# A change to a kernel

A Trainium2 kernel in raw Bass. Each change is traced through the code before it is run; then its result is given, and at the end why.

## The inputs

From the reference program:

~~~python
kernel_name = 'mk_prb_d1_jaxref_r8_9fa11b'
~~~

The reference program's inputs, by name, type and shape:

~~~text
L0_attn_x: float32 [32, 256, 128]
L0_attn_Wq: float32 [128, 128]
L0_attn_Wk: float32 [32, 128]
L0_attn_Wv: float32 [32, 128]
L0_attn_Wg: float32 [32, 128]
L0_attn_Wo: float32 [128, 128]
L0_attn_q_gain: float32 [16]
L0_attn_lambda_param: float32 [16]
L0_ffn_Wg: float32 [128, 8]
L0_ffn_W1: float32 [8, 128, 256]
L0_ffn_b1: float32 [8, 256]
L0_ffn_W2: float32 [8, 256, 128]
L0_ffn_b2: float32 [8, 128]
~~~

## The kernel

This version passes the check below. Parts that the changes do not touch are left out, as marked.

~~~python
import math
from contextlib import ExitStack
import numpy as np
import concourse.bass as bass
from concourse import mybir
F32 = mybir.dt.float32
F16 = mybir.dt.float16
BF16 = mybir.dt.bfloat16
I32 = mybir.dt.int32
U32 = mybir.dt.uint32
ALU = mybir.AluOpType
ACT = mybir.ActivationFunctionType
AX = mybir.AxisListType
P = 128
NB, S, D = 32, 256, 128
T = S // P
H, KVH = 16, 4
HD = D // H
HALF = HD // 2
REP = H // KVH
KV = KVH * HD
GF = KVH * 2
NE, HID = 8, 256
HC = HID // P
NPROJ = D + 3 * KV + NE
QKH = H + KVH
UNITS = 12
UW = 1024
RING = 4
LN_EPS = 1e-5
RMS_EPS = float(np.finfo(np.float32).eps)
SCALE = 1.0 / math.sqrt(HALF)
EXP_BIT = 1 << 23
F16_TOP = 14
TINY_MAX = 2.0 ** -40
RSQRT_MAGIC = 0x5F3759DF
GAIN_LIMIT = 8.0
GAIN_TINY = 1e-20
NEG = -1.0e30
NEWTON = 3 * 3
def steps(**counts):
    return dict(zip(counts, (int(n) for n in np.cumsum(list(counts.values())))))
STAT = steps(STATS=T, VAR_IN=1 + T, VAR=1)
TOPS = steps(TOP=T, LDIFF=1, INDEX=T, TOPF=1, HOT=1)
PREP = steps(SQUARES=1, SUMS=1, MS=1, RMS_GUESS=3, RMS_INV=NEWTON, RG=1, XR=1, ROT=3, KF=1, K_HIGH=1, KP=1, QF=T,
             Q_HIGH=1, QP=1, DEN=2, GATE0=2, GATE1=1)
STAT_STEPS, TOP_STEPS, PREP_STEPS = STAT["VAR"], TOPS["HOT"], PREP["GATE1"]
TAIL_STEPS = 1
FIRST_SETUP = 39
SCALES = steps(PEAKS=2, ONES=1, PEAK=1, DIAG=1, BOUND=1, HIDDEN=1, FLOOR=1, EXPONENT=1, UP=2, DOWN=1)
SMALL = 11 * 16
EXPERTS = 2 * 16
UNIT = []
for _f in range(2):
    for _g in range(0, KVH, 2):
        UNIT += [(_f, 0, ((_g, (0, 1)), (_g + 1, (2, 3)))), (_f, 0, ((_g, (2, 3)), (_g + 1, (0, 1)))),
                 (_f, 1, ((_g, (0, 1, 2, 3)), (_g + 1, (0, 1, 2, 3))))]
assert len(UNIT) == UNITS
SIZES = (4, 6, 11, 11)
NG = len(SIZES)
BATCH0 = [sum(SIZES[:g]) for g in range(NG + 1)]
GROUP_OF = [g for g in range(NG) for _ in range(SIZES[g])]
GROUP_TILES = [2 * n * S // P + NE - 1 for n in SIZES]
TILE0 = [sum(GROUP_TILES[:g]) for g in range(NG + 1)]
TILE_GROUP = [g for g in range(NG) for _ in range(GROUP_TILES[g])]
TILES = TILE0[NG]
MOST_TILES = max(GROUP_TILES)
MOST = T * max(SIZES)
NT = NB * T
WR = 6
YR = 4
YG = 4
AHEAD = 4
ROWS = [(2 * b + 1, 2 * b + 2) for b in range(10)] + [(b,) for b in range(21, 26)] + [(26, 27), (28, 29), (30, 31)]
ROWS += [()] * (NB + 1 - len(ROWS))
assert [n for rows in ROWS for n in rows] == list(range(1, NB))
PROJ = 14
XR = 16
COUNT_SLOT = [next(b for b in range(NB) if BATCH0[g + 1] - 1 in ROWS[b]) for g in range(NG)]
TILE_UNIT = 42
X_UNIT = {TILE_UNIT + 2 * j: j for j in range(TILES)}
IN_UNIT = {TILE_UNIT + 2 * j + 1: j for j in range(TILES)}
OUT_UNIT = {TILE_UNIT + 2 * j + 3: j for j in range(TILES)}
assert max(OUT_UNIT) < NB * UNITS
GATHER = {9: (0, 1, 2, 3), 14: (4,), 15: (5,), 16: (6,), 17: (7,), 18: (8,), 19: (9,), 21: (10, 11, 12), 22: (13, 14),
          23: (15, 16), 24: (17, 18), 25: (19, 20), 30: tuple(range(21, NB))}
COMBINE = {10: (0,), 11: (1,), 12: (2,), 13: (3,), 15: (4,), 16: (5,), 17: (6,), 18: (7,), 19: (8,), 20: (9,),
           22: (10, 11), 23: (12, 13), 24: (14, 15), 25: (16, 17), 26: (18, 19), 27: (20,),
           30: (21, 22, 23, 24), 31: (25, 26, 27, 28)}
COMBINE_LAST = (29, 30, 31)
for table in (GATHER, COMBINE):
    assert [n for b in sorted(table) for n in table[b]] == list(range(NB))[:None if table is GATHER else -len(COMBINE_LAST)]
BIAS2 = 4 * HID
PACK = BIAS2 + 2 * D
ROUNDS = 12
ROUTE = steps(UP=1, TILE_COUNT=1, PADDED=1, SCAN1=1, SCAN2=1, SCAN3=1, START=1, SLOT_OF=1, PICKED=1, POS=1, POS_INT=1,
              COMPARED=1, COUNTED=1, TABLE=1)
ROUTE_STEPS = ROUTE["TABLE"]
LAST = NB - 1
def misc_steps(b, u):
    rows = ROWS[b]
    turns = {0: ("pv_t", b - 1), 3: ("a_t", b - 1), 4: ("attn_out", b - 1)} if b > 0 else {}
    for n, first in zip(rows, (1, 5)):
        turns[first], turns[first + 1] = ("xn_t", n), ("proj", n)
    if b < LAST:
        turns[7], turns[8] = ("k_t", b + 1), ("q_t", b + 1)
    if b in COUNT_SLOT:
        turns[10] = ("ranks", COUNT_SLOT.index(b))
    return [turns[u]] if u in turns else []
TURNS = [("xn_t", 0), ("proj", 0), ("k_t", 0), ("q_t", 0)]
TURNS += [turn for b in range(NB) for u in range(UNITS) for turn in misc_steps(b, u)]
TURNS += [("pv_t", LAST), ("a_t", LAST), ("attn_out", LAST)]
TURN = {turn: n for n, turn in enumerate(TURNS)}
def at(n, per, k):
    return per * n + k
def pair(b):
    return b % 2
X_LOADS = [(0, 1), (1, 4), (4, 10), (10, 16), (16, 24), (24, 32)]
X_LOAD_OF = [i for i, (n0, n1) in enumerate(X_LOADS) for _ in range(n0, n1)]
W_FREE = NB - 2 * NE
def need(eng, signal, value):
    if not isinstance(value, int) or value > 0:
        eng.wait_ge(signal, value)
def moe_attention_kernel(nc, x, w_proj, wo_a, wo_b, gain, lam_col, w1, b1, w2, b2, cos_t, sin_t, gf_mask, ident, causal_neg, out):
    ctx = ExitStack()
    with ctx:
        def sb(name, shape, dt=F32):
            return ctx.enter_context(nc.sbuf_tensor(name, shape, dt))
        def pb(name, shape, dt=F32):
            return ctx.enter_context(nc.psum_tensor(name, shape, dt))
        def sem(name):
            return ctx.enter_context(nc.semaphore(name))
# ... lines 133 to 157 left out
        id16 = sb("id16", [P, P], F16)
        idb = sb("idb", [P, P], BF16)
        neg32 = sb("neg32", [P, P])
        negb = sb("negb", [P, P], BF16)
        gain_sb = sb("gain_sb", [P, H])
        gabs = sb("gabs", [P, H])
# ... lines 164 to 194 left out
        kT = sb("kT", [P, S], F16)
        kpad = [sb(f"kpad{i}", [P, 2, S], F16) for i in range(2)]
        egate = sb("egate", [P, T, KV])
        gden = sb("gden", [P, T, KV])
# ... lines 199 to 208 left out
        tri = sb("tri", [P, P], BF16)
        ones_b = sb("ones_b", [P, P], BF16)
        zeros_h = sb("zeros_h", [P, 2 * D], F16)
        ranks = sb("ranks", [P, (MOST + 1) * NE])
        count_i = sb("count_i", [P, NE], I32)
        tiles_i = sb("tiles_i", [P, NE], I32)
        scan = [sb(f"scan{i}", [P, 4 + NE]) for i in range(3)]
        ends = sb("ends", [P, NE])
        begins = sb("begins", [P, NE])
        slot_of = sb("slot_of", [P, MOST, NE])
        picked = sb("picked", [P, 2, MOST, NE])
        pos = sb("pos", [P, 2, MOST])
        pos_i = sb("pos_i", [P, 2, NT], U32)
        gate = sb("gate", [P, 2, NT])
        tile_row = sb("tile_row", [1, 7 * NE])
        below = sb("below", [1, MOST_TILES, NE])
        owner = sb("owner", [1, MOST_TILES])
        owner_i = sb("owner_i", [1, TILES], I32)
        probs = [sb(f"probs{i}", [P, UW]) for i in range(RING)]
        xg = [sb(f"xg{i}", [P, 2 * D], F16) for i in range(WR)]
        xgT = [sb(f"xgT{i}", [P, 2 * P], F16) for i in range(2)]
        hh = [sb(f"hh{i}", [P, HC, P], F16) for i in range(2)]
        hl = [sb(f"hl{i}", [P, HC, P], F16) for i in range(2)]
        y_sb = [sb(f"y_sb{i}", [P, D]) for i in range(YR)]
        yg = [sb(f"yg{i}", [P, T, 2, D]) for i in range(YG)]
        partial = sb("partial", [P, NB, T * D])
        w1_sb, w2_sb = partial[:, NB - 2 * NE:NB - NE, :], partial[:, NB - NE:, :]
        pvs = sb("pvs", [P, 2, S])
        pinv = sb("pinv", [P, 64])
        an = sb("an", [P, T, D])
        aT = sb("aT", [P, S])
        nmax = sb("nmax", [P, T, 32])
        nmaxT = sb("nmaxT", [P, S])
        credits = sb("credits", [P, 16])
        hold = sb("hold", [P, 1])
        sbank = [pb(f"sbank{i}", [P, UW]) for i in range(2)]
        pvbank = pb("pvbank", [P, 2, S])
        hbank = pb("hbank", [P, 512])
        ybank = pb("ybank", [P, 512])
        h_of = hbank[:, 0:HID].rearrange("p (c s) -> p c s", c=HC)
        y_of = ybank[:, 0:D]
        x_of = ybank[:, :].bitcast(F16)[:, 512:512 + 2 * P]
        x_slots = [nc.dram_tensor(f"x_slots{g}", (GROUP_TILES[g] * P, 2 * D), F16).ap() for g in range(NG)]
        y_slots = [nc.dram_tensor(f"y_slots{g}", (GROUP_TILES[g] * P, D), F32).ap() for g in range(NG)]
        b1_dram = nc.dram_tensor("b1_dram", (NE * HC, P), F32).ap()
        misc = pb("misc", [P, 512])
        misc16 = misc[:, :].bitcast(F16)
        def vw_view(p, kb, c0, c1):
            flat = vw[p][:, kb * 256:kb * 256 + 288].rearrange("p (g x) -> p g x", g=KVH)
            return flat[:, :, 0:64].rearrange("p g (f y) -> p g f y", f=2)[:, :, :, c0:c1]
        weights_in = sem("weights_in")
        w1_in = sem("w1_in")
        w1_psum = sem("w1_psum")
        b1_psum = sem("b1_psum")
        b1_turned = sem("b1_turned")
        b1_stored = sem("b1_stored")
        experts_in = sem("experts_in")
        x_in = [sem(f"x_in{i}") for i in range(len(X_LOADS))]
        out_stored = sem("out_stored")
        setup = sem("setup")
        zeros_ready = sem("zeros_ready")
        stat_step = sem("stat_step")
        ln_rstd = sem("ln_rstd")
        xn_step = sem("xn_step")
        split_step = sem("split_step")
        top_step = sem("top_step")
        prep_step = sem("prep_step")
        tail_step = sem("tail_step")
        prep_exp = sem("prep_exp")
        v_ready = sem("v_ready")
        k_ready = sem("k_ready")
        xnT_psum = sem("xnT_psum")
        proj_psum = sem("proj_psum")
        qT_psum = sem("qT_psum")
        kT_psum = sem("kT_psum")
        pvT_psum = sem("pvT_psum")
        aT_psum = sem("aT_psum")
        attn_psum = sem("attn_psum")
        ranks_psum = sem("ranks_psum")
        misc_evacuated = sem("misc_evacuated")
        scores_ready = sem("scores_ready")
        probs_ready = sem("probs_ready")
        pv_done = sem("pv_done")
        pv_evacuated = sem("pv_evacuated")
        h_psum = sem("h_psum")
        relu_done = sem("relu_done")
        hl_done = sem("hl_done")
        xT_psum = sem("xT_psum")
        xT_done = sem("xT_done")
        y_psum = sem("y_psum")
        y_evacuated = sem("y_evacuated")
        tile_in = [sem(f"tile_in{i}") for i in range(WR)]
        y_stored = [sem(f"y_stored{i}") for i in range(YR)]
        hot_ready = sem("hot_ready")
        route_step = sem("route_step")
        x_scattered = [sem(f"x_scattered{g}") for g in range(NG)]
        x_zeroed = [sem(f"x_zeroed{g}") for g in range(NG)]
        load_begun = sem("load_begun")
        scatter_begun = sem("scatter_begun")
        gather_begun = sem("gather_begun")
        y_gathered = [sem(f"y_gathered{i}") for i in range(YG)]
        w1_shifted = sem("w1_shifted")
        scale_step = sem("scale_step")
        peak_psum = sem("peak_psum")
        w_high = sem("w_high")
        w_scaled = sem("w_scaled")
        w_split = sem("w_split")
        comb_step = sem("comb_step")
        comb_done = sem("comb_done")
        max_psum = sem("max_psum")
        max_read = sem("max_read")
        block = ctx.enter_context(nc.Block())
        @block.sync
        def _(sp):
            def load_x(i):
                n0, n1 = X_LOADS[i]
                sp.dma_start(partial[:, n0:n1, :].rearrange("p n (t d) -> p n t d", t=T),
                             x[n0:n1].rearrange("n (t p) d -> p n t d", p=P)).then_inc(x_in[i], 16)
            def zero(g):
                sp.dma_start(x_slots[g].rearrange("(j p) c -> p j c", p=P),
                             zeros_h[:].unsqueeze(1).to_broadcast([P, GROUP_TILES[g], 2 * D])).then_inc(x_zeroed[g], 16)
            def load(j):
                g, r = TILE_GROUP[j], j % WR
                if j == TILE0[g]:
                    sp.wait_ge(route_step, at(g, ROUTE_STEPS, ROUTE["TABLE"]))
                    sp.wait_ge(x_scattered[g], 2 * T * SIZES[g] * 16)
                need(sp, y_evacuated, j - WR + 1)
                sp.sem_inc(load_begun, 1)
                e = sp.value_load(owner_i[0:1, j:j + 1], min_val=0, max_val=NE - 1)
                o = (j - TILE0[g]) * P
                sp.dma_start(xg[r][:], x_slots[g][o:o + P, :]).then_inc(tile_in[r], 16)
                sp.dma_start(wst[r][:].bitcast(I32).unsqueeze(1), wpack[:].bitcast(I32)[:, bass.ds(e, 1), :]).then_inc(tile_in[r], 16)
            def store_y(j):
                g = TILE_GROUP[j]
                o = (j - TILE0[g]) * P
                sp.wait_ge(y_evacuated, j + 1)
                sp.dma_start(y_slots[g][o:o + P, :], y_sb[j % YR][:]).then_inc(y_stored[j % YR], 16)
            def store(n):
                sp.wait_ge(comb_done, n + 1)
                sp.dma_start(out[n].rearrange("(t p) d -> p t d", p=P),
                             partial[:, n, :].rearrange("p (t d) -> p t d", t=T)).then_inc(out_stored, 16)
            load_x(0)
            for dst, src in ((wproj_sb[:], w_proj), (id32[:], ident), (gain_sb[:], gain), (cos_sb[:], cos_t),
                             (sin_sb[:], sin_t), (gfm_sb[:], gf_mask), (neg32[:], causal_neg),
                             (woa_sb[:], wo_a), (wob_sb[:], wo_b), (lamc[:], lam_col), (b1_sb[:], b1)):
                sp.dma_start(dst, src).then_inc(weights_in, 16)
            sp.dma_start(w1_raw, w1).then_inc(w1_in, 16)
            load_x(1)
            load_x(2)
            sp.wait_ge(b1_turned, 1)
            sp.dma_start(b1_dram, b1_rows[:]).then_inc(b1_stored, 16)
            sp.wait_ge(b1_stored, 16)
            sp.dma_start(w1_sb[P - 1:P], b1_dram.rearrange("(e c) p -> e (c p)", c=HC).unsqueeze(0)).then_inc(experts_in, 16)
            sp.dma_start(w2_sb, w2.rearrange("p e c d -> p e (c d)")).then_inc(experts_in, 16)
            sp.dma_start(wpack[:, :, BIAS2:PACK].bitcast(F32), b2.unsqueeze(0).to_broadcast([P, NE, D])).then_inc(w_split, 16)
            sp.wait_ge(zeros_ready, 1)
            zero(0)
            load_x(3)
            zero(1)
            sp.wait_ge(w_split, 16 + 2)
            load_x(4)
            load_x(5)
            for b in range(NB):
                if b > 0:
                    for n in COMBINE.get(b - 1, ()):
                        store(n)
                for u in range(UNITS):
                    j = X_UNIT.get(b * UNITS + u)
                    if j is None:
                        continue
                    if j == 0:
                        for ahead in range(AHEAD):
                            load(ahead)
                        zero(2)
                    if j == 5:
                        zero(3)
                    if j > 0:
                        store_y(j - 1)
                    if j + AHEAD < TILES:
                        load(j + AHEAD)
                    if j == TILES - 1:
                        store_y(j)
            for n in COMBINE[LAST] + COMBINE_LAST:
                store(n)
            sp.wait_ge(out_stored, 16 * NB)
        @block.tensor
        def _(pe):
            def xn_transposes(b):
                pe.wait_ge(misc_evacuated, TURN["xn_t", b] + 1)
                pe.wait_ge(xn_step, at(b, T, T))
                for t in range(T):
                    last = pe.transpose(misc[:, t * P:(t + 1) * P], xn[pair(b)][:, t, :], id32[:])
                last.then_inc(xnT_psum, 1)
            def projection(b):
                pe.wait_ge(misc_evacuated, TURN["proj", b] + 1)
                for t in range(T):
                    last = pe.matmul(misc[:, t * NPROJ:(t + 1) * NPROJ], xnT[:, t * P:(t + 1) * P],
                                     wproj_sb[:], start=True, stop=True)
                last.then_inc(proj_psum, 1)
            def q_transposes(b):
                pe.wait_ge(misc_evacuated, TURN["q_t", b] + 1)
                pe.wait_ge(prep_step, at(b, PREP_STEPS, PREP["QP"]))
                for r in range(REP):
                    for t in range(T):
                        o = (r * T + t) * P
                        last = pe.transpose(misc16[:, o:o + P], qp[:, t, r].rearrange("p a b c -> p (a b c)"), id16[:])
                last.then_inc(qT_psum, 1)
            def k_transposes(b):
                pe.wait_ge(misc_evacuated, TURN["k_t", b] + 1)
                pe.wait_ge(prep_step, at(b, PREP_STEPS, PREP["KP"]))
                for t in range(T):
                    last = pe.transpose(misc16[:, t * P:(t + 1) * P], kp[:, t].rearrange("p a b c -> p (a b c)"), id16[:])
                last.then_inc(kT_psum, 1)
            def rank_sums(g):
                pe.wait_ge(misc_evacuated, TURN["ranks", g] + 1)
                pe.wait_ge(hot_ready, at(g, 1, 1))
                gt = T * SIZES[g]
                pe.matmul(misc[:, 0:gt * NE], tri[:], hot2[:, 0:gt * NE], start=True, stop=False, skip_group_check=True)
                for t in range(gt):
                    later = gt - t
                    last = pe.matmul(misc[:, (t + 1) * NE:(gt + 1) * NE].rearrange("p (n e) -> p n e", e=NE), ones_b[:],
                                     hot2[:, t * NE:(t + 1) * NE].unsqueeze(1).to_broadcast([P, later, NE]),
                                     start=False, stop=(t == gt - 1), skip_group_check=True)
                last.then_inc(ranks_psum, 1)
            def pv_transposes(b):
                pe.wait_ge(misc_evacuated, TURN["pv_t", b] + 1)
                pe.wait_ge(pv_evacuated, at(b, 1, 2))
                for t in range(T):
                    for f in range(2):
                        o = (t * 2 + f) * P
                        last = pe.transpose(misc[:, o:o + P], pvs[:, f, t * P:(t + 1) * P], id32[:])
                last.then_inc(pvT_psum, 1)
            def a_transposes(b):
                pe.wait_ge(misc_evacuated, TURN["a_t", b] + 1)
                for t in range(T):
                    last = pe.transpose(misc[:, t * P:(t + 1) * P], an[:, t, :], id32[:])
                last.then_inc(aT_psum, 1)
            def attention_out(b):
                pe.wait_ge(misc_evacuated, TURN["attn_out", b] + 1)
                for t in range(T):
                    last = pe.matmul(misc[:, t * P:(t + 1) * P], aT[:, t * P:(t + 1) * P], wo_sb[:], start=True, stop=True)
                last.then_inc(attn_psum, 1)
            def score_unit(b, u, general):
                f, kb, parts = UNIT[u]
                bank = sbank[u % 2]
                w = S // (kb + 1)
                for n, (g, heads) in enumerate(parts):
                    o = bank[:, n * 512:(n + 1) * 512].rearrange("p (r q) -> p r q", q=w)[:, :, 0:P]
                    pe.matmul(o, negb[:], idb[:].unsqueeze(1).to_broadcast([P, len(heads), P]), start=True, stop=False,
                              skip_group_check=True)
                for n, (g, heads) in enumerate(parts):
                    strip = slice(32 * g, 32 * g + 32)
                    rhs = qT[pair(b)][strip, heads[0]:heads[-1] + 1, kb * P:S]
                    o = bank[:, n * 512:(n + 1) * 512]
                    last = pe.matmul(o, kpad[pair(b)][strip, f, kb * P:(kb + 1) * P], rhs, start=False, stop=not general,
                                     skip_group_check=True)
                for n, (g, heads) in enumerate(parts):
                    o = bank[:, n * 512:(n + 1) * 512]
                    if general:
                        for j, r in enumerate(heads):
                            hh = (2 * g + f) * REP + r
                            last = pe.matmul(o[:, j * w:(j + 1) * w], id32[:, hh:hh + 1].to_broadcast([P, P]),
                                             nmaxT[:, kb * P:S], start=False, stop=True, skip_group_check=True)
                last.then_inc(scores_ready, 1)
            def scores(b, u, general):
                pe.wait_ge(probs_ready, at(b, UNITS, u + 1))
                if u == 0:
                    pe.wait_ge(misc_evacuated, TURN["q_t", b] + 2)
                    pe.wait_ge(k_ready, at(b, 2, 2))
                score_unit(b, u, general)
            def exact_maxima(b, current):
                pe.wait_ge(misc_evacuated, TURN["q_t", b] + 2)
                pe.wait_ge(k_ready, at(b, 2, 2))
                if current is not None:
                    pe.wait_ge(probs_ready, at(current, UNITS, UNITS + 1))
                for n in range(ROUNDS):
                    pe.wait_ge(max_read, at(b, ROUNDS + 1, n + 1))
                    t, gfs = (0, (2 * n, 2 * n + 1)) if n < 4 else (1, (n - 4,))
                    w = (t + 1) * P
                    for j, gf in enumerate(gfs):
                        for r in range(REP):
                            o = sbank[0][:, (j * REP + r) * w:(j * REP + r + 1) * w]
                            strip = slice(32 * (gf // 2), 32 * (gf // 2) + 32)
                            pe.matmul(o, qT[pair(b)][strip, r, t * P:(t + 1) * P], kpad[pair(b)][strip, gf % 2, 0:w],
                                      start=True, stop=False, skip_group_check=True)
                            last = pe.matmul(o[:, t * P:w], idb[:], negb[:], start=False, stop=True,
                                             skip_group_check=True)
                    last.then_inc(max_psum, 1)
                pe.wait_ge(max_read, at(b, ROUNDS + 1, ROUNDS + 1))
                for t in range(T):
                    last = pe.transpose(sbank[0][0:32, t * P:(t + 1) * P], nmax[:, t, :], id32[:])
                last.then_inc(max_psum, 1)
                pe.wait_ge(max_read, at(b, ROUNDS + 1, ROUNDS + 2))
            def values(b, u):
                f, kb, parts = UNIT[u]
                pe.wait_ge(probs_ready, at(b, UNITS, u + 3))
                if u == 0:
                    pe.wait_ge(v_ready, at(b, 2, 2))
                    pe.wait_ge(pv_evacuated, at(b, 1, 1))
                first = u % (UNITS // 2) == 0
                for n, (g, heads) in enumerate(parts):
                    gf = 2 * g + f
                    for j, r in enumerate(heads):
                        w = S // (kb + 1)
                        rhs = probs[u % RING][:, n * 512 + j * w:n * 512 + (j + 1) * w]
                        last = pe.matmul(pvbank[32 * r:32 * r + 32, f, kb * P:S],
                                         vw[pair(b)][:, (kb * GF + gf) * 32:(kb * GF + gf + 1) * 32], rhs,
                                         start=first, stop=(n == 1 and parts[0][0] == KVH - 2 and kb == 1),
                                         skip_group_check=True)
                last.then_inc(pv_done, 1)
            def tile_x(j):
                r = j % WR
                pe.wait_ge(tile_in[r], 32 * (j // WR + 1))
                need(pe, y_evacuated, j - 1)
                for n in range(2):
                    last = pe.transpose(x_of[:, n * P:(n + 1) * P], xg[r][:, n * D:(n + 1) * D], id16[:])
                last.then_inc(xT_psum, 1)
            def tile_in_h(j):
                r = j % WR
                pe.wait_ge(xT_done, j + 1)
                need(pe, hl_done, j)
                xh, xl = xgT[j % 2][:, 0:P], xgT[j % 2][:, P:2 * P]
                for c in range(HC):
                    o = h_of[:, c, :]
                    high, low = (wst[r][:, n * HID + c * P:n * HID + (c + 1) * P] for n in (0, 1))
                    pe.matmul(o, low, xh, start=True, stop=False)
                    pe.matmul(o, high, xh, start=False, stop=False)
                    last = pe.matmul(o, high, xl, start=False, stop=True)
                last.then_inc(h_psum, 1)
            def tile_out(j):
                r = j % WR
                pe.wait_ge(hl_done, j + 1)
                if j < TILES - 1:
                    pe.wait_ge(xT_done, j + 2)
                else:
                    pe.wait_ge(y_evacuated, j)
                for c in range(HC):
                    high, low = (wst[r][:, n * HID + c * P:n * HID + (c + 1) * P] for n in (2, 3))
                    pe.matmul(y_of, hh[j % 2][:, c, :], high, start=(c == 0), stop=False)
                    pe.matmul(y_of, hh[j % 2][:, c, :], low, start=False, stop=False)
                    last = pe.matmul(y_of, hl[j % 2][:, c, :], high, start=False, stop=(c == HC - 1))
                last.then_inc(y_psum, 1)
            def tiles(unit):
                if unit in X_UNIT:
                    tile_x(X_UNIT[unit])
                if unit in OUT_UNIT:
                    tile_out(OUT_UNIT[unit])
                if unit in IN_UNIT:
                    tile_in_h(IN_UNIT[unit])
            def weight_scales(b, u):
                if (b, u) == (1, 1):
                    pe.wait_ge(scale_step, SCALES["ONES"])
                    pe.transpose(hbank[0:2, 0:P], peak[:], id32[:]).then_inc(peak_psum, 1)
                if (b, u) == (1, 3):
                    pe.wait_ge(scale_step, SCALES["DIAG"])
                    pe.matmul(hbank[:, 256:258], ones2[:], peak_diag[:], start=True, stop=True).then_inc(peak_psum, 1)
            def seq(b, general):
                for u in range(UNITS):
                    if u < UNITS - 1:
                        scores(b, u + 1, general)
                    elif b < LAST:
                        if general:
                            exact_maxima(b + 1, b)
                        scores(b + 1, 0, general)
                    tiles(b * UNITS + u)
                    weight_scales(b, u)
                    for step, n in misc_steps(b, u):
# ... lines 576 to 586 left out
            for n in range(4):
                last = pe.matmul(sbank[n // 2][:, n % 2 * 512:(n % 2 + 1) * 512], less_last[:],
                                 w1_raw[:, 2 * n:2 * n + 2, :].rearrange("p e h -> p (e h)"), start=True, stop=True)
            last.then_inc(w1_psum, 1)
            misc_work["k_t"](0)
            misc_work["q_t"](0)
            def all_sequences(general):
                pe.wait_ge(w1_shifted, 2)
                if general:
                    exact_maxima(0, None)
                scores(0, 0, general)
                for b in range(NB):
                    seq(b, general)
            with pe.If(general_path):
                all_sequences(True)
            with pe.Else():
                all_sequences(False)
            for step in ("pv_t", "a_t", "attn_out"):
                misc_work[step](LAST)
        @block.scalar
        def _(act):
            def exps(b, u, general):
                act.wait_ge(pv_done, at(b, UNITS, u + 1))
                act.wait_ge(scores_ready, at(b, UNITS, u + 1))
                f, kb, parts = UNIT[u]
                dst, src = probs[u % RING], sbank[u % 2]
                if general:
                    w = S // (kb + 1)
                    for n, (g, heads) in enumerate(parts):
                        for j, r in enumerate(heads):
                            a, h = n * 512 + j * w, g * REP + r
                            last = nc.scalar.activation(dst[:, a:a + w], src[:, a:a + w], ACT.Exp,
# ... lines 619 to 622 left out
            def x_copy(j):
                act.wait_ge(xT_psum, j + 1)
                need(act, h_psum, j - 1)
                nc.scalar.activation(xgT[j % 2][:], x_of, ACT.Copy).then_inc(xT_done, 1)
            def relu(j):
                act.wait_ge(h_psum, j + 1)
                need(act, y_psum, j - 1)
                nc.scalar.activation(hh[j % 2][:], h_of, ACT.Relu).then_inc(relu_done, 1)
            def prep_exps(b):
                act.wait_ge(top_step, at(b, TOP_STEPS, TOPS["LDIFF"]))
                if b > 0:
                    act.wait_ge(prep_step, at(b - 1, PREP_STEPS, PREP["GATE1"]))
                nc.scalar.activation(egate[:], proj[b % PROJ][:, :, D + 2 * KV:D + 3 * KV], ACT.Exp, scale=-1.0)
                nc.scalar.activation(eldiff[:], ldiff[:, b, :], ACT.Exp).then_inc(prep_exp, 1)
            def weights_high(b, u):
                if b != 1 or u not in (6, 7, 8, 9):
                    return
                act.wait_ge(scale_step, SCALES["DOWN"])
                n, half = divmod(u - 6, 2)
                es = slice(half * NE // 2, (half + 1) * NE // 2)
                w, scale = ((w1_sb, up[:, 2:3]), (w2_sb, up[:, 1:2]))[n]
                nc.scalar.activation(wpack[:, es, 2 * n * HID:(2 * n + 1) * HID], w[:, es, :], ACT.Copy, scale=scale)\
                  .then_inc(w_high, 1)
            def seq(b, general):
                for u in range(UNITS):
                    exps(b, u, general)
                    unit = b * UNITS + u
                    if unit in X_UNIT:
                        x_copy(X_UNIT[unit])
                    if unit in IN_UNIT:
                        relu(IN_UNIT[unit])
                    if u == 3 and b < LAST:
                        prep_exps(b + 1)
                    weights_high(b, u)
# ... lines 657 to 664 left out
            with act.If(general_path):
                for b in range(NB):
                    seq(b, True)
            with act.Else():
                for b in range(NB):
                    seq(b, False)
        @block.gpsimd
        def _(pool):
            def layer_rstd(n):
                pool.wait_ge(stat_step, at(n, STAT_STEPS, STAT["VAR"]))
                nc.gpsimd.tensor_tensor(rstd[:, n % 4], vare[:, n % 4], mhalf[:], ALU.pow).then_inc(ln_rstd, 1)
            def scatter(n):
                g = GROUP_OF[n]
                if n == BATCH0[g]:
                    pool.wait_ge(route_step, at(g, ROUTE_STEPS, ROUTE["POS_INT"]))
                    pool.wait_ge(x_zeroed[g], 16)
                pool.wait_ge(split_step, at(n, 2, 2))
                pool.sem_inc(scatter_begun, 1)
                for t in range(T):
                    for k in range(2):
                        c = n * T + t
                        pool.indirect_dma_start(x_slots[g], bass.IndirectOffsetOnAxis(ap=pos_i[:, k, c:c + 1], axis=0),
                                                xhl[:, n % XR, t, :], None).then_inc(x_scattered[g], 16)
# ... lines 688 to 725 left out
        def _(dve):
# ... lines 727 to 729 left out
            dve.tensor_copy(id16[:], id32[:]).then_inc(setup, 1)
            dve.tensor_copy(idb[:], id32[:]).then_inc(setup, 1)
            dve.tensor_copy(negb[:], neg32[:]).then_inc(setup, 1)
            for j in range(NE):
                dve.memset(iota8[:, j:j + 1], float(j)).then_inc(setup, 1)
# ... lines 735 to 737 left out
            for p in range(2):
                for kb in range(2):
                    dve.memset(vw_view(p, kb, HALF, HALF + 1), 1.0).then_inc(setup, 1)
            dve.tensor_scalar(gtmp[:], gain_sb[:], -1.0, None, ALU.mult).then_inc(setup, 1)
            dve.wait_ge(setup, 20)
# ... lines 743 to 771 left out
            def ln_stats(n):
                rows = partial[:, n, :].rearrange("p (t d) -> p t d", t=T)
                dve.wait_ge(x_in[X_LOAD_OF[n]], 16)
                for t in range(T):
                    dve.bn_stats(stats[:, t, :], rows[:, t, :]).then_inc(stat_step, 1)
                dve.wait_ge(stat_step, at(n, STAT_STEPS, STAT["STATS"]))
                dve.memset(hold[:], 0.0).then_inc(stat_step, 1)
                for t in range(T):
                    dve.bn_aggr(mv[:, n % 4, t, :], stats[:, t, :]).then_inc(stat_step, 1)
                dve.wait_ge(stat_step, at(n, STAT_STEPS, STAT["VAR_IN"]))
                dve.tensor_scalar(vare[:, n % 4, :], mv[:, n % 4, :, 1], LN_EPS, None, ALU.add).then_inc(stat_step, 1)
# ... lines 783 to 796 left out
            def ln_apply(n):
                rows = partial[:, n, :].rearrange("p (t d) -> p t d", t=T)
                dve.wait_ge(ln_rstd, at(n, 1, 1))
                for t in range(T):
                    dve.tensor_scalar(xn[pair(n)][:, t, :], rows[:, t, :], mv[:, n % 4, t, 0:1], rstd[:, n % 4, t:t + 1],
                                      ALU.subtract, ALU.mult).then_inc(xn_step, 1)
            def xnT_evacuate(n):
                dve.wait_ge(xnT_psum, at(n, 1, 1))
                dve.tensor_copy(xnT[:], misc[:, 0:S]).then_inc(misc_evacuated, 1)
            def xn_split(n):
                if n >= XR:
                    g = GROUP_OF[n - XR]
                    dve.wait_ge(x_scattered[g], 2 * T * SIZES[g] * 16)
                dve.wait_ge(xn_step, at(n, T, T))
                rows = xn[pair(n)][:, :, 0:D - 1]
                high, low = xhl[:, n % XR, :, 0:D - 1], xhl[:, n % XR, :, D:2 * D - 1]
                dve.tensor_copy(high, rows).then_inc(split_step, 1)
                dve.wait_ge(split_step, at(n, 2, 1))
                dve.tensor_tensor(low, rows, high, ALU.subtract).then_inc(split_step, 1)
            def merge_hot(g):
                dve.wait_ge(top_step, at(BATCH0[g + 1], TOP_STEPS, 0))
                t0, t1 = T * BATCH0[g], T * BATCH0[g + 1]
                dve.tensor_tensor(hot2[:, 0:(t1 - t0) * NE], hot[:, 0, t0:t1].rearrange("p t e -> p (t e)"),
                                  hot[:, 1, t0:t1].rearrange("p t e -> p (t e)"), ALU.add).then_inc(hot_ready, 1)
            def take_ranks(g):
                n = (T * SIZES[g] + 1) * NE
                dve.wait_ge(ranks_psum, at(g, 1, 1))
                dve.tensor_copy(ranks[:, 0:n], misc[:, 0:n]).then_inc(misc_evacuated, 1)
            def route(g):
                def after_step(name):
                    dve.wait_ge(route_step, at(g, ROUTE_STEPS, ROUTE[name]))
# ... lines 828 to 843 left out
                dve.tensor_tensor(slot_of[:, 0:gt], ranks[:, 0:gt * NE].rearrange("p (t e) -> p t e", e=NE),
                                  begins[:].unsqueeze(1).to_broadcast([P, gt, NE]), ALU.add).then_inc(route_step, 1)
                after_step("SLOT_OF")
                for k in range(2):
# ... lines 848 to 855 left out
            def tile_table(g):
                n = GROUP_TILES[g]
                wide = [1, n, NE]
                dve.tensor_tensor(below[:, 0:n], ends[0:1, :].unsqueeze(1).to_broadcast(wide),
                                  tile_row[:, 0:n].unsqueeze(2).to_broadcast(wide), ALU.is_le).then_inc(route_step, 1)
                dve.wait_ge(route_step, at(g, ROUTE_STEPS, ROUTE["COMPARED"]))
                dve.tensor_reduce(owner[:, 0:n], below[:, 0:n], AX.X, ALU.add).then_inc(route_step, 1)
                dve.wait_ge(route_step, at(g, ROUTE_STEPS, ROUTE["COUNTED"]))
                dve.tensor_scalar(owner_i[:, TILE0[g]:TILE0[g + 1]], owner[:, 0:n], float(NE - 1), None, ALU.min).then_inc(route_step, 1)
            def proj_evacuate(n):
                dve.wait_ge(proj_psum, at(n, 1, 1))
                dve.tensor_copy(proj[n % PROJ][:].rearrange("p t n -> p (t n)"), misc[:, 0:T * NPROJ]).then_inc(misc_evacuated, 1)
            def choose(n):
# ... lines 869 to 878 left out
                dve.wait_ge(top_step, at(n, TOP_STEPS, TOPS["TOPF"]))
                dve.tensor_tensor(hot[:, :, n * T:n * T + T, :], iota8[:].unsqueeze(1).unsqueeze(1).to_broadcast([P, 2, T, NE]),
                                  topf[:].rearrange("p t j -> p j t").unsqueeze(3).to_broadcast([P, 2, T, NE]),
                                  ALU.is_equal).then_inc(top_step, 1)
            def squares(b):
                dve.wait_ge(misc_evacuated, TURN["proj", b] + 2)
                qk = proj[b % PROJ][:, :, 0:QKH * HD]
                dve.tensor_tensor(sq[:], qk, qk, ALU.mult).then_inc(prep_step, 1)
                dve.wait_ge(prep_step, at(b, PREP_STEPS, PREP["SQUARES"]))
                dve.tensor_reduce(ms[:], sq[:].rearrange("p t (h e) -> p (t h) e", e=HD), AX.X, ALU.add).then_inc(prep_step, 1)
                dve.wait_ge(prep_step, at(b, PREP_STEPS, PREP["SUMS"]))
                dve.tensor_scalar(ms[:], ms[:], 1.0 / HD, RMS_EPS, ALU.mult, ALU.add).then_inc(prep_step, 1)
            def head_rms(b):
                dve.wait_ge(prep_step, at(b, PREP_STEPS, PREP["MS"]))
                rsqrt(b, rinv[:], ms[:], rt0[:], rt1[:], PREP["MS"])
            def gates(b):
# ... lines 895 to 897 left out
                dve.wait_ge(prep_step, at(b, PREP_STEPS, PREP["DEN"]))
                two = slice(b * T, b * T + T)
                dve.reciprocal(gate[:, 0, two], wden[:]).then_inc(prep_step, 1)
                dve.reciprocal(gsig[:], gden[:]).then_inc(prep_step, 1)
                dve.wait_ge(prep_step, at(b, PREP_STEPS, PREP["GATE0"]))
                dve.tensor_tensor(gate[:, 1, two], gate[:, 0, two], eldiff[:], ALU.mult).then_inc(prep_step, 1)
                for kb in range(2):
                    v = proj[b % PROJ][:, kb, D + KV:D + 2 * KV].rearrange("p (g f d) -> p g f d", g=KVH, f=2)
                    s = gsig[:, kb, :].rearrange("p (g f d) -> p g f d", g=KVH, f=2)
                    dve.tensor_tensor(vw_view(pair(b), kb, 0, HALF), v, s, ALU.mult).then_inc(v_ready, 1)
            def rotate(b):
                dve.wait_ge(prep_step, at(b, PREP_STEPS, PREP["RMS_INV"]))
                dve.tensor_tensor(rg[:], rinv[:], qmul[:].rearrange("p t h -> p (t h)"), ALU.mult).then_inc(prep_step, 1)
                dve.wait_ge(prep_step, at(b, PREP_STEPS, PREP["RG"]))
                qk = proj[b % PROJ][:, :, 0:QKH * HD].rearrange("p t (h e) -> p t h e", e=HD)
                rgb = rg[:].rearrange("p (t h) -> p t h", t=T).unsqueeze(3).to_broadcast([P, T, QKH, HD])
                dve.tensor_tensor(xr[:], qk, rgb, ALU.mult).then_inc(prep_step, 1)
                dve.wait_ge(prep_step, at(b, PREP_STEPS, PREP["XR"]))
                cosb = cos_sb[:].unsqueeze(2).to_broadcast([P, T, QKH, HD])
                dve.tensor_tensor(ra[:], xr[:], cosb, ALU.mult).then_inc(prep_step, 1)
                for f in range(2):
                    sinb = sin_sb[:, :, f * HALF:(f + 1) * HALF].unsqueeze(2).to_broadcast([P, T, QKH, HALF])
                    dve.tensor_tensor(rb[:, :, :, f * HALF:(f + 1) * HALF],
                                                xr[:, :, :, (1 - f) * HALF:(2 - f) * HALF], sinb, ALU.mult).then_inc(prep_step, 1)
                dve.wait_ge(prep_step, at(b, PREP_STEPS, PREP["ROT"]))
                dve.tensor_tensor(kf[:], ra[:, :, H:QKH, :], rb[:, :, H:QKH, :], ALU.add).then_inc(prep_step, 1)
            def k_parts(b):
                k4 = kf[:].rearrange("p t g (f d) -> p (t g f) d", f=2).unsqueeze(2).to_broadcast([P, T * GF, 2, HALF])
                kv = kp[:].rearrange("p t a (s z) d -> p (t a) s z d", s=2)
                kh, kl = kv[:, :, :, 0, :], kv[:, :, :, 1, :]
                dve.wait_ge(prep_step, at(b, PREP_STEPS, PREP["KF"]))
                dve.tensor_copy(kh, k4).then_inc(prep_step, 1)
                dve.wait_ge(prep_step, at(b, PREP_STEPS, PREP["K_HIGH"]))
                dve.tensor_tensor(kl, k4, kh, ALU.subtract).then_inc(prep_step, 1)
            def q_parts(b):
                for t in range(T):
                    qa, qb = (a[:, t, 0:H, :].rearrange("p (g r) e -> p g r e", g=KVH) for a in (ra, rb))
                    dve.tensor_tensor(qf[:, t].rearrange("p r g e -> p g r e"), qa, qb, ALU.add).then_inc(prep_step, 1)
                n = T * REP * GF
                q4 = qf[:].rearrange("p t r g (f d) -> p (t r g f) d", f=2).unsqueeze(2).to_broadcast([P, n, 2, HALF])
                qv = qp[:].rearrange("p t r a s d -> p (t r a) s d")
                dve.wait_ge(prep_step, at(b, PREP_STEPS, PREP["QF"]))
                dve.tensor_copy(qv[:, :, 0:2, :], q4).then_inc(prep_step, 1)
                dve.wait_ge(prep_step, at(b, PREP_STEPS, PREP["Q_HIGH"]))
                dve.tensor_tensor(qv[:, :, 2:4, :], q4, qv[:, :, 0:2, :], ALU.subtract).then_inc(prep_step, 1)
            def qT_evacuate(b):
                dve.wait_ge(qT_psum, at(b, 1, 1))
                dve.tensor_copy(qT[pair(b)][:].rearrange("p r s -> p (r s)"), misc16[:, 0:REP * S]).then_inc(misc_evacuated, 1)
            def kT_evacuate(b):
                dve.wait_ge(kT_psum, at(b, 1, 1))
                dve.tensor_copy(kT[:], misc16[:, 0:S]).then_inc(misc_evacuated, 1)
            def k_padded(b):
                dve.wait_ge(misc_evacuated, TURN["k_t", b] + 2)
                for f in range(2):
                    dve.tensor_scalar(kpad[pair(b)][:, f, :], kT[:], fm_sb[:, f:f + 1], None, ALU.mult)\
                       .then_inc(k_ready, 1)
            def exact_maxima(b):
                with dve.If(general_path):
                    for n in range(ROUNDS):
                        dve.wait_ge(max_psum, at(b, ROUNDS + 1, n + 1))
                        t, gfs = (0, (2 * n, 2 * n + 1)) if n < 4 else (1, (n - 4,))
                        m = len(gfs) * REP
                        o = gfs[0] * REP
                        dve.tensor_reduce(nmax[:, t, o:o + m], sbank[0][:].rearrange("p (m w) -> p m w", m=m),
                                          AX.X, ALU.max, negate=True).then_inc(max_read, 1)
                    dve.wait_ge(max_psum, at(b, ROUNDS + 1, ROUNDS + 1))
                    dve.tensor_copy(nmaxT[0:32, :], sbank[0][0:32, 0:S]).then_inc(max_read, 1)
            def pv_evacuate(b):
                dve.wait_ge(pv_done, at(b, UNITS, UNITS + RING))
                dve.tensor_copy(pvs[:], pvbank[:]).then_inc(pv_evacuated, 1)
            def normalise(b):
                dve.wait_ge(pvT_psum, at(b, 1, 1))
                v = misc[:].rearrange("p (n e) -> p n e", e=8)
                dve.reciprocal(pinv[:], v[:, :, HALF]).then_inc(tail_step, 1)
                dve.wait_ge(tail_step, at(b, TAIL_STEPS, 1))
                dve.tensor_tensor(an[:].rearrange("p t (n d) -> p (t n) d", d=HALF), v[:, :, 0:HALF],
                                  pinv[:].unsqueeze(2).to_broadcast([P, 64, HALF]), ALU.mult).then_inc(misc_evacuated, 1)
            def aT_evacuate(b):
                dve.wait_ge(aT_psum, at(b, 1, 1))
                dve.tensor_copy(aT[:], misc[:, 0:S]).then_inc(misc_evacuated, 1)
            def final_add(b):
                dve.wait_ge(attn_psum, at(b, 1, 1))
                dve.tensor_tensor(partial[:, b, :], misc[:, 0:S], partial[:, b, :], ALU.add).then_inc(misc_evacuated, 1)
            def combine(n):
                dve.wait_ge(y_gathered[n % YG], 64 * (n // YG + 1))
                dve.wait_ge(misc_evacuated, TURN["attn_out", n] + 2)
                for k in range(2):
                    if k == 1:
                        dve.wait_ge(comb_step, at(n, T, T))
                    for t in range(T):
                        c = n * T + t
                        rows = partial[:, n, t * D:(t + 1) * D]
                        last = dve.scalar_tensor_tensor(out=rows, in0=yg[n % YG][:, t, k, :], scalar=gate[:, k, c:c + 1], in1=rows,
                                                        op0=ALU.mult, op1=ALU.add)
                        if k == 0:
                            last.then_inc(comb_step, 1)
                last.then_inc(comb_done, 1)
            def y_evacuate(j):
                dve.wait_ge(y_psum, j + 1)
                need(dve, y_stored[j % YR], 16 * (j // YR))
                dve.scalar_tensor_tensor(out=y_sb[j % YR][:], in0=y_of, scalar=y_scale[:, 0:1], in1=wst[j % WR][:, BIAS2:PACK].bitcast(F32),
                                         op0=ALU.mult, op1=ALU.add).then_inc(y_evacuated, 1)
            def low_part(j):
                dve.wait_ge(relu_done, j + 1)
                dve.scalar_tensor_tensor(out=hl[j % 2][:], in0=h_of, scalar=0.0, in1=hh[j % 2][:],
                                         op0=ALU.max, op1=ALU.subtract).then_inc(hl_done, 1)
            def tiles(unit):
                if unit in OUT_UNIT:
                    y_evacuate(OUT_UNIT[unit])
                if unit in IN_UNIT:
                    low_part(IN_UNIT[unit])
            def after_scale(name):
                dve.wait_ge(scale_step, SCALES[name])
            def weight_peaks():
                dve.wait_ge(w1_shifted, 2)
                dve.wait_ge(experts_in, EXPERTS)
                for j, w in enumerate((w1_sb.rearrange("p e h -> p (e h)"), w2_sb.rearrange("p e h -> p (e h)"))):
                    dve.tensor_reduce(peak[:, j:j + 1], w, AX.X, ALU.max, apply_absolute_value=True).then_inc(scale_step, 1)
                dve.memset(ones2[:], 1.0).then_inc(scale_step, 1)
                dve.memset(xhl[:, XR // 2:, :, D - 1:D], 1.0)
                dve.memset(xhl[:, XR // 2:, :, 2 * D - 1:2 * D], 0.0)
            def weight_peak():
                dve.wait_ge(peak_psum, 1)
                dve.tensor_reduce(peak_all[:], hbank[0:2, 0:P], AX.X, ALU.max).then_inc(scale_step, 1)
                after_scale("PEAK")
                dve.tensor_scalar(peak_diag[:], id32[0:2, 0:2], peak_all[:, 0:1], None, ALU.mult).then_inc(scale_step, 1)
# ... lines 1024 to 1039 left out
            def weight_low():
                dve.wait_ge(w_high, 2)
                dve.scalar_tensor_tensor(out=wpack[:, :, HID:2 * HID], in0=w1_sb, scalar=up[:, 2:3], in1=wpack[:, :, 0:HID],
                                         op0=ALU.mult, op1=ALU.subtract).then_inc(w_split, 1)
            def setup_work(b, k):
                if (b, k) == (0, 11):
                    weight_peaks()
                if (b, k) == (1, 2):
                    weight_peak()
                if (b, k) == (1, 4):
                    weight_bounds()
                if (b, k) == (1, 12):
                    weight_low()
# ... lines 1053 to 1083 left out
            def tail(b, k):
                if k == 0:
                    pv_evacuate(b)
                    normalise(b)
                if k == 4:
                    aT_evacuate(b)
                if k == 5:
                    final_add(b)
            def routing(b, k):
                for g in range(NG):
                    if (b, k) == (COUNT_SLOT[g], 9):
                        merge_hot(g)
                    if (b, k) == (COUNT_SLOT[g], 11):
                        take_ranks(g)
                    if (b, k) == (COUNT_SLOT[g] + 1, 1):
                        route(g)
                    if (b, k) == (COUNT_SLOT[g] + 1, 5):
                        tile_table(g)
            def seq(b):
                for k in range(UNITS + 1):
                    if b > 0:
                        tail(b - 1, k)
                    if k >= 1:
                        tiles(b * UNITS + k - 1)
                    rows_work(b, k)
                    if b < LAST:
                        prepare(b + 1, k)
                    routing(b, k)
                    setup_work(b, k)
                    for i, n in enumerate(COMBINE.get(b, ())):
                        if k == 3 * i + 2:
                            combine(n)
                    if k == 11 and b < LAST:
                        exact_maxima(b + 1)
            general_path = dve.value_load(big_i[0:1, 0:1], min_val=0, max_val=1)
# ... lines 1119 to 1151 left out
def tables():
    pos = np.arange(S, dtype=np.float32)
    angles = np.arange(0, HD, 2, dtype=np.float32) / np.float32(HD) * np.float32(math.pi)
    radius = np.float32(1.0) / (np.float32(1.0) + pos[:, None] * np.float32(0.01))
    ang = pos[:, None] * angles[None, :]
    cos, sin = radius * np.cos(ang), radius * np.sin(ang)
    cos_t = np.concatenate([cos, cos], 1).reshape(T, P, HD).transpose(1, 0, 2)
    sin_t = np.concatenate([sin, -sin], 1).reshape(T, P, HD).transpose(1, 0, 2)
    gf_mask = (np.arange(P)[:, None] // 16 == np.arange(GF)[None, :]).astype(np.float32)
    ident = np.eye(P, dtype=np.float32)
    causal = np.where(np.arange(P)[None, :] > np.arange(P)[:, None], NEG, 0.0).astype(np.float32)
    return cos_t, sin_t, gf_mask, ident, causal
def kernel(L0_attn_x, L0_attn_Wq, L0_attn_Wk, L0_attn_Wv, L0_attn_Wg, L0_attn_Wo, L0_attn_q_gain,
           L0_attn_lambda_param, L0_ffn_Wg, L0_ffn_W1, L0_ffn_b1, L0_ffn_W2, L0_ffn_b2):
# ... lines 1166 to 1189 left out
    arrays = {n: np.ascontiguousarray(v) for n, v in arrays.items()}
    nc = _bacc.Bacc("TRN2", target_bir_lowering=False, num_devices=1)
    args = {n: nc.dram_tensor(f"in_{n}", v.shape, mybir.dt.from_np(v.dtype), kind="ExternalInput").ap()
            for n, v in arrays.items()}
    out = nc.dram_tensor("out_y", (NB, S, D), F32, kind="ExternalOutput").ap()
    moe_attention_kernel(nc, out=out, **args)
    r = _run(nc, [{f"in_{n}": v for n, v in arrays.items()}], core_ids=[0])
    return r.results[0]["out_y"]
~~~

## The check

Each version is built for the chip and then run in the instruction-level simulator with its race detector on. The run must end, and the outputs must be finite and agree with the reference within bounds. A version can fail by a data race, a semaphore race, a deadlock, NaN or inf, wrong values, a read of memory that it has not written, or a refusal by the build. The simulator fills memory that was never written with NaN and refuses most reads of bytes that still belong to an earlier tile.

## Change 1, to the kernel above

~~~diff
--- before.py
+++ after.py
@@ -286,6 +286,7 @@
         attn_psum = sem("attn_psum")
         ranks_psum = sem("ranks_psum")
         misc_evacuated = sem("misc_evacuated")
+        mask_turn = sem("mask_turn")
         scores_ready = sem("scores_ready")
         probs_ready = sem("probs_ready")
         pv_done = sem("pv_done")
@@ -452,16 +453,26 @@
                 f, kb, parts = UNIT[u]
                 bank = sbank[u % 2]
                 w = S // (kb + 1)
-                for n, (g, heads) in enumerate(parts):
-                    o = bank[:, n * 512:(n + 1) * 512].rearrange("p (r q) -> p r q", q=w)[:, :, 0:P]
-                    pe.matmul(o, negb[:], idb[:].unsqueeze(1).to_broadcast([P, len(heads), P]), start=True, stop=False,
-                              skip_group_check=True)
+                def mask(turn):
+                    if turn == 1:
+                        pe.wait_ge(mask_turn, at(b, 2 * UNITS, 2 * (u + 1)))
+                    for n, (g, heads) in enumerate(parts):
+                        half = (turn + n) % 2
+                        rows = slice(half * 64, half * 64 + 64)
+                        o = bank[:, n * 512:(n + 1) * 512].rearrange("p (r q) -> p r q", q=w)[:, :, rows]
+                        last = pe.matmul(o, negb[rows, :], idb[rows, rows].unsqueeze(1).to_broadcast([64, len(heads), 64]),
+                                         start=(turn == 0), stop=(turn == 1 and not general), skip_group_check=True)
+                        if turn == 0:
+                            last.then_inc(mask_turn, 1)
+                    return last
+                mask(0)
                 for n, (g, heads) in enumerate(parts):
                     strip = slice(32 * g, 32 * g + 32)
                     rhs = qT[pair(b)][strip, heads[0]:heads[-1] + 1, kb * P:S]
                     o = bank[:, n * 512:(n + 1) * 512]
-                    last = pe.matmul(o, kpad[pair(b)][strip, f, kb * P:(kb + 1) * P], rhs, start=False, stop=not general,
-                                     skip_group_check=True)
+                    pe.matmul(o, kpad[pair(b)][strip, f, kb * P:(kb + 1) * P], rhs, start=False, stop=False,
+                              skip_group_check=True)
+                last = mask(1)
                 for n, (g, heads) in enumerate(parts):
                     o = bank[:, n * 512:(n + 1) * 512]
                     if general:
~~~

### Trace

1. The diff, in order.
 - A new semaphore `mask_turn`.
 - In `score_unit`, the one K=128 mask matmul per part becomes `mask(turn)`. Each call covers 64 rows of `negb`/`idb` and the 64 matching columns of each head block, in the two banks of `sbank[u % 2]`. Turn 0 has `start=True` and increments `mask_turn` once per part. Turn 1 first waits for `at(b, 2 * UNITS, 2 * (u + 1))`.
 - The score matmuls lose `last` and always have `stop=False`. `last = mask(1)` follows them. The `general` additions stay after it.

2. Is the split mask the same matrix? Formerly out[p, q] = sum over k of negb[k, p]·idb[k, q] = negb[q, p]. With k and q both limited to the same 64 indices, the identity block still picks out negb[q, p]. Part 0 does half 0 then half 1, and part 1 does half 1 then half 0, so all 128 columns of every head block are covered once. With `w` = 256 (kb = 0) the slice picks q 0..127 of each 256-wide block, as before; with `w` = 128 it picks the whole block. The values agree.

3. Shapes and operand rules. `negb[rows, :]` is [64, 128] bf16 starting at partition 0 or 64. `idb[rows, rows]` broadcast is [64, heads, 64], starting at the same partition. N is 2·64 = 128 or 4·64 = 256, within 512. The output has 128 partitions inside one bank. Row starts 0 and 64 are among those allowed. `negb` and `idb` are written in setup under the same names, before the first scores as before.

4. Written bits. Turn 0 with `start=True` clears the whole 2 KiB bank on all four quadrants and sets bits only for its own columns. The score matmul without start adds on those and overwrites on the others, whose bits are clear. Every one of the 512 columns now has its bit set, and turn 1 adds -1e30 or 0 to the score. An add in the other order still gives about -1e30, and Exp gives 0. No stale data enters. In the general path the `nmaxT` product is added afterwards with the bits set, which also works.

5. Semaphore values. Each unit gives 2 increments. Unit (0,0) waits for 2; (0,1) waits for 4; (0,11) waits for 24; (1,0) waits for 24 + 2 = 26; (31,11) waits for 744 + 24 = 768. `scores` runs through each (b, u) once in that order, in either branch. The increments come from earlier matmuls on the same queue, so the wait can always be met, and no later unit's increments can be out early because those matmuls are issued after the wait. No deadlock and no ambiguous count here.

6. Does `scores_ready` still cover the unit? `last` is now part 1's turn-1 mask (or the general matmul). The Trainium skill's tensor engine page states that MATMULs start and complete in program order, so the earlier scores and part 0's mask have ended when it fires. ScalarE's read is ordered. Reuse of the bank two units later waits for `probs_ready` at 12b + u + 1, which follows that read.

7. Are writes from different row tiles into one bank kept apart? The skill's PSUM page says that different row tiles may not write one bank at the same time and that software must synchronise them. Completion in order does not prevent overlap, since disjoint row groups start about 4 ns apart. Formerly each mask used rows 0..127, so the 32-row score matmul of that bank shared rows with it, and each bank had only one score matmul. That overlap of rows is gone.

8. Unit 0, parts g = 0 and 1, banks A and B of `sbank[0]`:
 - mask turn 0: rows 0..63 → A, rows 64..127 → B;
 - scores: rows 0..31 → A, rows 32..63 → B;
 - wait `mask_turn` ≥ 2;
 - mask turn 1: rows 64..127 → A, rows 0..63 → B.
 Mask against mask in A: rows 0..63, then rows 64..127. The wait for both turn-0 increments closes this pair.
 Score against turn 1 in A: rows 0..31 stream 512 columns into A. The next matmul into A uses rows 64..127, which are disjoint, and the wait names only turn-0 masks. No semaphore is incremented by the scores, so no wait holds the mask until the score ends.
 Turn 0 against score in B: rows 64..127, then rows 32..63, again disjoint and with no wait at all between them.

9. A middle unit, u = 6, g = 2 and 3: turn 0 puts rows 0..63 → A, and the score uses rows 64..95 → A with no wait. Turn 1 puts rows 0..63 → B after score rows 96..127 → B, with no wait that covers the score. Unit (31, 11) has the same parts with kb = 1. The open pairs occur in each unit.

10. Could the differing tile heights (64 for the masks, 32 for the scores) serialise them? The measured collision was between row tiles of one tiling mode, and these pairs differ in mode. The Trainium skill does not say that a change of mode drains the array. Its general rule on row tiles has no such exception. This leaves real doubt about whether the pair is flagged. The same-mode pairs are closed by `mask_turn`.

11. Other places. The `exact_maxima` code is unchanged; it enters `sbank[0]` after `probs_ready` (its first call after `w1_shifted`), and the following scores enter after the last `max_read`. The Exp code is partly left out, but its printed waits are untouched.

12. Weighing. Values, written bits, shapes and counts close. What stays open is the score matmul against a mask half of disjoint rows in one bank, which `mask_turn` does not order. It is met in the first unit. The forecast is a PSUM bank conflict reported as a race, with the reservation that tiles of different modes may be treated as ordered, in which case the version would pass.

Verdict before the run: it fails with a data race (chance of passing: 42 in 100).

### Result

The version passed the check. It also gave the right result on a Trainium2 chip.

## Why change 1 passed

A near version failed with a data race:

~~~text
PsumBankConflict: PSUM bank conflict (core 0): PE WRITE(sbank0) and the earlier PE WRITE(sbank0) both use PSUM bank 0, partitions 0-31, and nothing orders them: the earlier instruction is PE instruction #20 and engine PE is only synchronized with PE instructions through #19. PSUM collision: two Tensor Engine matmuls from different row tiles (stationary operands at SBUF partitions 0 and 64, tiling mode 64x128) write the same PSUM bank quadrant (partitions 0-127 and 0-127) without ordering. The PE array runs different row tiles of one tiling mode concurrently; on trn2 this is NRT error 1004 (PSUM_COLLISION) at 4 or more fp32 columns per matmul and silently wrong sums at 1-2 columns.
[cut]
~~~

From that version to this one:

~~~diff
--- before.py
+++ after.py
@@ -287,4 +287,5 @@
         ranks_psum = sem("ranks_psum")
         misc_evacuated = sem("misc_evacuated")
+        mask_turn = sem("mask_turn")
         scores_ready = sem("scores_ready")
         probs_ready = sem("probs_ready")
@@ -453,17 +454,24 @@
                 bank = sbank[u % 2]
                 w = S // (kb + 1)
-                for turn in range(2):
+                def mask(turn):
+                    if turn == 1:
+                        pe.wait_ge(mask_turn, at(b, 2 * UNITS, 2 * (u + 1)))
                     for n, (g, heads) in enumerate(parts):
                         half = (turn + n) % 2
                         rows = slice(half * 64, half * 64 + 64)
                         o = bank[:, n * 512:(n + 1) * 512].rearrange("p (r q) -> p r q", q=w)[:, :, rows]
-                        pe.matmul(o, negb[rows, :], idb[rows, rows].unsqueeze(1).to_broadcast([64, len(heads), 64]),
-                                  start=(turn == 0), stop=False, skip_group_check=True)
+                        last = pe.matmul(o, negb[rows, :], idb[rows, rows].unsqueeze(1).to_broadcast([64, len(heads), 64]),
+                                         start=(turn == 0), stop=(turn == 1 and not general), skip_group_check=True)
+                        if turn == 0:
+                            last.then_inc(mask_turn, 1)
+                    return last
+                mask(0)
                 for n, (g, heads) in enumerate(parts):
                     strip = slice(32 * g, 32 * g + 32)
                     rhs = qT[pair(b)][strip, heads[0]:heads[-1] + 1, kb * P:S]
                     o = bank[:, n * 512:(n + 1) * 512]
-                    last = pe.matmul(o, kpad[pair(b)][strip, f, kb * P:(kb + 1) * P], rhs, start=False, stop=not general,
-                                     skip_group_check=True)
+                    pe.matmul(o, kpad[pair(b)][strip, f, kb * P:(kb + 1) * P], rhs, start=False, stop=False,
+                              skip_group_check=True)
+                last = mask(1)
                 for n, (g, heads) in enumerate(parts):
                     o = bank[:, n * 512:(n + 1) * 512]
~~~

The easiest place to break is two 64-row mask matmuls of one bank. In bank A, turn 0 uses rows 0..63 and turn 1 rows 64..127. Both have 64-row tiles and write all 128 partitions, so the array could run them together.

What orders them is `pe.wait_ge(mask_turn, at(b, 2 * UNITS, 2 * (u + 1)))`, met only when both turn-0 masks of the unit have ended: 2 for the first unit, 768 for the last.

The near version had `for turn in range(2):` with no semaphore and both turns before the scores. Its message names that pair: operands at partitions 0 and 64, mode 64x128, one bank, nothing ordering them. This version adds the increment and the wait, and also moves turn 1 behind the scores; no run separates the two edits.

The mask-against-score pairs have no semaphore, but they differ in height: 64 rows against 32. The message limits concurrency to "different row tiles of one tiling mode", and the PSUM page's measured collision is likewise within one mode. That different modes are kept apart is inferred from this wording, the checker's silence and the right chip result.

The written bits hold too: turn 0 clears the bank, the scores set every column's bit, and turn 1 adds.

The trace in hindsight. Step 8 found "no wait at all between them" for mask against score, and step 12 made that the forecast. Step 10 had the deciding distinction, that "these pairs differ in mode", but then leaned on the tensor tiling guide's general sentence. Steps 8 and 10 had also found, rightly, that `mask_turn` closes the same-mode pairs, so no same-mode pair in one bank stayed open. `slice(half * 64, half * 64 + 64)` against `slice(32 * g, 32 * g + 32)` shows that masks pair only with masks, and each bank gets one score matmul per unit. The general sentence, taken alone, does support the suspicion; the measured case and the message are narrower.

Step 7 is also loose: the old mask used 128 rows against the score's 32, so that kernel too mixed tile heights in one bank. Shared rows do distinguish it from the new disjoint pairs, but that was not shown to be what matters. The overlap is also not gone everywhere: in unit 0, the score on rows 0..31 of bank A still shares rows with turn 0, and the score on rows 32..63 of bank B with turn 1.

Step 9 mislabels its unit. By the `UNIT` loop, u = 6 has f = 1 with g = 0 and 1; the parts g = 2 and 3 with kb = 0 belong to units 3, 4, 9 and 10. The row sets it lists are right for those units, and its conclusion that disjoint mask and score pairs occur in each unit stands.

Steps 2 to 6 recount correctly, including 26 and 768.

To carry over. When a K=128 matmul is split into row halves that write one PSUM bank, list the matmuls into that bank by row tile and tiling mode, and look for a completion wait between each pair of different row tiles of one mode. Program order alone does not order those.
